# A change to a kernel

A Trainium2 kernel in raw Bass. Each change is traced through the code before it is run; then its result is given, and at the end why.

## The inputs

From the reference program:

~~~python
kernel_name = 'mk_conv_preact_d1_conv_nchw256_e9570a'
_drawn_inputs = setup_inputs
def setup_inputs(seed: int = 0):
    np.random.seed(seed)
    _w = jnp.asarray
    def _rec_inputs():
        import jax
        import jax.numpy as jnp
        _gk = jax.random.key(seed)
        x = -7.109e-05 + 0.9999 * jax.random.normal(jax.random.fold_in(_gk, 1), (16, 256, 128, 128), jnp.float32)
        return x
    x = _rec_inputs()
    def _L0_conv_setup():
        import jax, jax.numpy as jnp
        import numpy as np
        POS_IDX = np.array([0, 2, 4, 10, 14, 20, 22, 24])
        NEG_IDX = np.array([6, 7, 8, 11, 13, 16, 17, 18])
        def _build_rpdc_kernel(weight):
            C = weight.shape[0]
            w = weight.reshape(C, 1, 9)
            tap = w[:, :, 1:]
            buf = jnp.zeros((C, 1, 25), dtype=weight.dtype)
            buf = buf.at[:, :, POS_IDX].set(tap)
            buf = buf.at[:, :, NEG_IDX].set(-tap)
            return buf.reshape(C, 1, 5, 5)
        key = jax.random.key(seed)
        kx, kw = jax.random.split(key)
        x = jax.random.normal(kx, (16, 256, 128, 128), dtype=jnp.float32)
        weight = jax.random.normal(kw, (256, 1, 3, 3), dtype=jnp.float32) * 0.1
        return {'x': x, 'weight': weight}
    _L0_conv_all = _L0_conv_setup()
    _L0_conv_in = {k: v for k, v in _L0_conv_all.items() if k in ('weight', )}
    del _L0_conv_all
    return {
        "x": x,
        "L0_conv_weight": _L0_conv_in["weight"],
    }
def setup_inputs(seed=0):
    import zlib
    import numpy as np
    out = dict(_drawn_inputs(seed))
    spreads = {}
    factors = {}
    for name, (base, spread) in spreads.items():
        noise = np.random.default_rng([zlib.crc32(name.encode()), seed]).standard_normal(out[name].shape)
        drawn = base * np.exp(spread * noise) if base else spread * noise
        out[name] = jnp.asarray(drawn.astype(out[name].dtype))
    for name, factor in factors.items():
        out[name] = (out[name] * factor).astype(out[name].dtype)
    return out
~~~

## The kernel

This version passes the check below.

~~~python
from contextlib import ExitStack
import numpy as np
import concourse.bass as bass
from concourse import mybir
F32 = mybir.dt.float32
ALU = mybir.AluOpType
ACT = mybir.ActivationFunctionType
P = 128
BLK = 32
QR = P // BLK
HP = P // 2
HALO = 2
OUTW = BLK - 2 * HALO
TAPS = 8
PERIOD = 5
DIAGS = 5 + QR - 1
NJ = DIAGS * PERIOD
TURNS = NJ // (2 * QR)
CG = 8
QB = 4
QUADS = 4
SLOTS = 5
ZR = 4
PAIRS = CG // 2
RING = 4
EPS = 1e-5
POS = [0, 2, 4, 10, 14, 20, 22, 24]
NEG = [6, 7, 8, 11, 13, 16, 17, 18]
QUADRANTS = (0, 2, 1, 3)
EVENT = 1
AHEAD = 3
CROSSED = 4
WIDES = 4
CROSSINGS = 2
def preact_conv(nc, x, taps, band_mask, out):
    B, C, H, W = x.shape
    G = C // CG
    assert H == P and B // QB == QUADS
    T = G * QUADS
    PITCH = W + HALO
    NBLK = -(-(QB * PITCH - HALO) // OUTW)
    WP = NBLK * OUTW
    UP = QB * PITCH
    IS = BLK + 2
    WIDE = NBLK - CROSSED
    REPS = -(-OUTW // PERIOD)
    N_ALL = CG * H * W
    ZEROS = 3 + 2 * SLOTS
    ULEN = (CG - 1) * UP + (NBLK - 1) * OUTW + BLK
    x_q = x.rearrange("(k b) (g c) (i q) w -> g k b q i c w", b=QB, c=CG, q=QR)
    out_q = out.rearrange("(k b) (g c) (i q) w -> g k b q i c w", b=QB, c=CG, q=QR)
    with ExitStack() as ctx:
        def sb(name, shape, dt=F32):
            return ctx.enter_context(nc.sbuf_tensor(name, shape, dt))
        def sem(name):
            return ctx.enter_context(nc.semaphore(name))
        xt = sb("xt", [P, SLOTS, CG, WP])
        u = sb("u", [P, 2, ULEN])
        patches = sb("patches", [P, RING, 2 * NBLK, IS])
        z = sb("z", [P, ZR, NBLK, BLK])
        unused = sb("unused", [P, CG, W])
        bands = sb("bands", [P, CG, DIAGS, BLK])
        periods = sb("periods", [P, C, NJ])
        mask = sb("mask", [P, REPS * PERIOD])
        ones = sb("ones", [P, P])
        eps = sb("eps", [P, 1])
        spare = sb("spare", [P, 1])
        sums = sb("sums", [P, 2, QB])
        minus_mean = sb("minus_mean", [P, SLOTS, QB])
        root = sb("root", [P, QB])
        inverse = sb("inverse", [P, QB])
        scale = sb("scale", [P, QB])
        shift = sb("shift", [P, QB])
        scratch = xt[:, SLOTS - 1].rearrange("p c w -> p (c w)")[:, 0:TURNS * 2 * P + C]
        tap_rows = [slice(q * BLK, q * BLK + TAPS) for q in range(QR)]
        wide = ctx.enter_context(nc.psum_tensor("wide", [P, WIDES, 512], F32))
        crossed = ctx.enter_context(nc.psum_tensor("crossed", [P, CROSSINGS, 512], F32))
        totals = ctx.enter_context(nc.psum_tensor("totals", [P, 512 // QB, QB], F32))
        stat = ctx.enter_context(nc.psum_tensor("stat", [P, 512 // QB, QB], F32))
        var, mean_p, half_p, ratio_p = (stat[:, j, :] for j in range(4))
        loaded = [[sem(f"loaded{k}_{b}") for b in range(QB)] for k in range(SLOTS)]
        stored = [sem(f"stored{b}") for b in range(QB)]
        consts_in = sem("consts_in")
        ones_set = sem("ones_set")
        zeros_set = sem("zeros_set")
        bands_zeroed = sem("bands_zeroed")
        period_made = [sem(f"period_made{q}") for q in range(QR)]
        period_kept = sem("period_kept")
        band_made = sem("band_made")
        sum_made = sem("sum_made")
        square_made = sem("square_made")
        totals_made = sem("totals_made")
        mean_made = sem("mean_made")
        root_made = sem("root_made")
        inverse_made = sem("inverse_made")
        half_made = sem("half_made")
        ratio_made = sem("ratio_made")
        scale_made = sem("scale_made")
        shift_made = sem("shift_made")
        u_made = sem("u_made")
        patches_made = sem("patches_made")
        lower_wide = sem("lower_wide")
        lower_crossed = sem("lower_crossed")
        wide_made = sem("wide_made")
        crossed_made = sem("crossed_made")
        wide_kept = sem("wide_kept")
        total_begun = sem("total_begun")
        z_made = sem("z_made")
        added = sem("added")
        def image(j, b):
            return xt[:, j % SLOTS, :, b * PITCH:b * PITCH + W]
        def u_image(buf, b):
            first = u[:, buf, HALO + b * PITCH:HALO + b * PITCH + 1]
            return bass.AP(tensor=first.tensor, offset=first.offset, ap=[first.ap[0], [UP, CG], [1, W]])
        block = ctx.enter_context(nc.Block())
        def in_steps(engine, quads, front, step, back):
            for t in range(front):
                quads(t, t)
            assert (T - front - back) % step == 0
            with engine.Fori(0, (T - front - back) // step) as i:
                for j in range(step):
                    quads(i * step + (front + j), front + j)
            for t in range(T - back, T):
                quads(t, t)
        def load(engine, t, b):
            for q in QUADRANTS:
                engine.dma_start(image(t, b)[q * BLK:(q + 1) * BLK], x_q[t // QUADS, t % QUADS, b, q])\
                    .then_inc(loaded[t % SLOTS][b], 16)
        def store_half(engine, b, half):
            c = slice(half * CG // 2, (half + 1) * CG // 2)
            for q in QUADRANTS:
                engine.dma_start(out_q[G - 1, QUADS - 1, b, q][:, c], image(T - 1, b)[q * BLK:(q + 1) * BLK, c])\
                    .then_inc(stored[b], 16)
        @block.sync
        def _(sp):
            def reload(t, b):
                if t + SLOTS < T:
                    sp.wait_ge(stored[b], (t + 1) * 16 * QR)
                    load(sp, t + SLOTS, b)
            def store(t, b):
                sp.wait_ge(added, (t + 1) * CG)
                for q in QUADRANTS:
                    sp.dma_start(out_q[t // QUADS, t % QUADS, b, q], image(t, b)[q * BLK:(q + 1) * BLK])\
                        .then_inc(stored[b], 16)
            for t in range(SLOTS):
                if t == SLOTS - 1:
                    for q in range(QR):
                        sp.wait_ge(period_made[q], 2 * TURNS)
                for b in range(QB):
                    if t > 0 or b % 2 == 0:
                        load(sp, t, b)
            for t in range(T - 1):
                store(t, 0)
                store(t, 1)
                store(t, 2)
                reload(t, 0)
                store(t, 3)
                reload(t, 1)
                reload(t, 2)
                reload(t, 3)
            for half in range(2):
                sp.wait_ge(added, (T - 1) * CG + (half + 1) * CG // 2)
                for b in range(QB if half == 0 else QB // 2):
                    store_half(sp, b, half)
            for b in range(QB):
                sp.wait_ge(stored[b], (T + 1) * 16 * QR)
        @block.tensor
        def _(pe):
            lower, upper = slice(0, HP), slice(HP, P)
            halves = (lower, upper)
            def weights(c, rows, shift, half):
                e = QR * (1 - shift) - HALO + 2 * half
                return bands[rows, c, e:e + 2, :]
            def moving(j, c, rows, shift):
                pair = patches[:, (j * PAIRS + c // 2) % RING].rearrange("p (c n) i -> p c n i", c=2)
                return pair[rows, c % 2, :, 1 + shift:1 + shift + BLK]
            def to_wide(j, c, rows, shift, half, start=False, stop=False):
                return nc.tensor.matmul(
                    wide[halves[half], (j * CG + c) % WIDES, 0:WIDE * BLK], weights(c, rows, shift, half),
                    moving(j, c, rows, shift)[:, 0:WIDE], start=start, stop=stop)
            def to_crossed(j, c, rows, shift, half, start=False, stop=False):
                at = c % 2 * CROSSED * BLK
                return nc.tensor.matmul(
                    crossed[halves[1 - half], (j * PAIRS + c // 2) % CROSSINGS, at:at + CROSSED * BLK],
                    weights(c, rows, shift, half), moving(j, c, rows, shift)[:, WIDE:NBLK],
                    start=start and c % 2 == 0, stop=stop and c % 2 == 1, skip_group_check=True)
            def channel(n, j, c, between=None):
                lead = n < T * CG if isinstance(n, int) else True
                late = 1 <= n <= T * CG if isinstance(n, int) else True
                later = 2 <= n if isinstance(n, int) else True
                one, two = ((j, c - d) if c >= d else (j - 1, c - d + CG) for d in (1, 2))
                if lead:
                    to_wide(j, c, lower, 0, 1, start=True)
                if late:
                    pe.wait_ge(lower_wide, n)
                    pe.nop(nofuse=True)
                    to_wide(*one, upper, 0, 0)
                if lead:
                    to_wide(j, c, lower, 0, 0, start=True)
                if late:
                    to_wide(*one, upper, 0, 1, stop=True)
                if lead:
                    to_wide(j, c, lower, 1, 1).then_inc(lower_wide, 1)
                if late:
                    to_wide(*one, upper, -1, 0, stop=True).then_inc(wide_made, 1)
                if between is not None:
                    between(lower)
                if lead:
                    if c % 2 == 0 and not (isinstance(n, int) and n < 4):
                        pe.wait_ge(z_made, n - 2)
                        pe.nop(nofuse=True)
                    to_crossed(j, c, lower, 0, 1, start=True)
                if later:
                    pe.wait_ge(lower_crossed, n - c % 2)
                    pe.nop(nofuse=True)
                    to_crossed(*two, upper, 0, 0)
                if lead:
                    to_crossed(j, c, lower, 1, 1)
                if later:
                    to_crossed(*two, upper, -1, 0, stop=True)
                if lead:
                    to_crossed(j, c, lower, 0, 0, start=True).then_inc(lower_crossed, 1)
                if later:
                    to_crossed(*two, upper, 0, 1, stop=True).then_inc(crossed_made, 1)
                if between is not None:
                    between(upper)
            def total(rows, what, n):
                if rows == upper:
                    pe.wait_ge(total_begun, n)
                    pe.nop(nofuse=True)
                for half in range(2):
                    mm = nc.tensor.matmul(totals[halves[half], what, :], ones[rows, 0:HP], sums[rows, what, :],
                                          start=rows == lower, stop=rows == upper)
                mm.then_inc(total_begun if rows == lower else totals_made, 1)
            def quads(t, j):
                first = isinstance(t, int) and t == 0
                last = isinstance(t, int) and t == T - 1
                what = slice(0, 1) if isinstance(t, int) and t == T - 2 else slice(0, 2)
                def statistics(rows):
                    if rows == lower:
                        pe.wait_ge(square_made, (t + 2) * QB)
                        if what.stop == 2:
                            pe.wait_ge(sum_made, (t + 3) * QB)
                            pe.nop(nofuse=True)
                    total(rows, what, t + 4)
                for c in range(CG):
                    pairs = t * PAIRS + c // 2
                    if first:
                        pe.wait_ge(band_made, c + 1)
                        pe.nop(nofuse=True)
                    elif j % QUADS == 0 or not isinstance(t, int):
                        pe.wait_ge(added, (t - 1) * CG + c + 2)
                    if c % 2 == 0:
                        pe.wait_ge(patches_made, pairs + 1)
                        if not (first and c // 2 < 2):
                            pe.wait_ge(wide_kept, pairs - 1)
                    pe.nop(nofuse=True)
                    channel(t * CG + c, j, c, statistics if c == EVENT and not last else None)
            pe.wait_ge(consts_in, 16 * (QR + 1))
            for turn in range(TURNS):
                for k in range(2):
                    for q in range(QR):
                        if turn > 0 and k == 0:
                            pe.wait_ge(period_kept, (turn - 1) * QR + q + 1)
                        chosen = scratch[tap_rows[q], (turn * 2 + k) * P:(turn * 2 + k + 1) * P]
                        nc.tensor.matmul(wide[:, q, k * C:(k + 1) * C], chosen, scratch[tap_rows[q], TURNS * 2 * P:TURNS * 2 * P + C],
                                         start=True, stop=True).then_inc(period_made[q], 1)
                if turn == 2:
                    pe.wait_ge(ones_set, 2)
                    pe.wait_ge(sum_made, QB)
                    total(lower, slice(1, 2), 1)
                    total(upper, slice(1, 2), 1)
            pe.wait_ge(square_made, QB)
            total(lower, slice(0, 1), 2)
            total(upper, slice(0, 1), 2)
            pe.wait_ge(sum_made, 2 * QB)
            total(lower, slice(1, 2), 3)
            total(upper, slice(1, 2), 3)
            pe.wait_ge(period_kept, NJ // 2)
            pe.wait_ge(zeros_set, ZEROS)
            in_steps(pe, quads, 2, 2, 2)
            for n in range(2):
                channel(T * CG + n, T, n)
        @block.scalar
        def _(act):
            def sum_x(t, j, b):
                act.wait_ge(loaded[j % SLOTS][b], ((t - j) // SLOTS + j // SLOTS + 1) * 16 * QR)
                if not isinstance(t, int) or t > 0:
                    act.wait_ge(totals_made, t + 1)
                if b > 0:
                    act.wait_ge(sum_made, t * QB + b)
                elif not isinstance(t, int) or t > 0:
                    act.wait_ge(square_made, t * QB)
                nc.scalar.activation(unused[:, :, :], image(j, b), ACT.Identity,
                                     accum_out=sums[:, 1, b:b + 1]).then_inc(sum_made, 1)
            def make_mean(t, j):
                act.wait_ge(totals_made, t + 1 if isinstance(t, int) and t == 0 else t + 2)
                nc.scalar.activation(minus_mean[:, j % SLOTS, :], totals[:, 1, :], ACT.Identity, scale=-1.0 / N_ALL)\
                    .then_inc(mean_made, 1)
            def squares(t, j, b):
                if b > 0:
                    act.wait_ge(square_made, t * QB + b)
                else:
                    act.wait_ge(mean_made, t + 1)
                    act.wait_ge(sum_made, t * QB + QB)
                nc.scalar.activation(unused[:, :, :], image(j, b), ACT.Square,
                                     bias=minus_mean[:, j % SLOTS, b:b + 1],
                                     accum_out=sums[:, 0, b:b + 1]).then_inc(square_made, 1)
            def take_root(t, j):
                act.wait_ge(totals_made, t + 2 if isinstance(t, int) and t == 0 else t + 3)
                if not isinstance(t, int) or t >= 1:
                    act.wait_ge(shift_made, t)
                nc.scalar.activation(var, totals[:, 0, :], ACT.Identity, bias=eps[:, :], scale=1.0 / N_ALL)\
                    .then_inc(root_made, 1)
                nc.scalar.activation(mean_p, minus_mean[:, j % SLOTS, :], ACT.Identity).then_inc(root_made, 1)
                nc.scalar.activation(root[:, :], totals[:, 0, :], ACT.Sqrt, bias=eps[:, :], scale=1.0 / N_ALL)\
                    .then_inc(root_made, 1)
            def normalize(t, j, b):
                act.wait_ge(shift_made, t + 1)
                if not isinstance(t, int) or t >= 2:
                    act.wait_ge(patches_made, (t - 1) * PAIRS)
                nc.scalar.activation(u_image(j % 2, b), image(j, b), ACT.Identity,
                                     scale=scale[:, b:b + 1], bias=shift[:, b:b + 1]).then_inc(u_made, 1)
            def after_event(t, j):
                left = T - 1 - t if isinstance(t, int) else T
                if left >= 1:
                    take_root(t + 1, j + 1)
                if left >= 2:
                    make_mean(t + 2, j + 2)
                    squares(t + 2, j + 2, 0)
                if left >= 1:
                    for b in range(QB):
                        normalize(t + 1, j + 1, b)
                if left >= 2:
                    for b in range(1, QB):
                        squares(t + 2, j + 2, b)
                if left >= 3:
                    for b in range(QB):
                        sum_x(t + 3, j + 3, b)
            for q in range(QR):
                act.dma_start(scratch[tap_rows[q]], taps[q]).then_inc(consts_in, 16)
            act.dma_start(mask[:, :], band_mask).then_inc(consts_in, 16)
            load(act, 0, 1)
            load(act, 0, 3)
            act.wait_ge(ones_set, 2)
            nc.scalar.activation(spare[:, :], ones[:, 0:1], ACT.Sqrt)
            for b in range(QB):
                sum_x(0, 0, b)
            make_mean(0, 0)
            for b in range(QB):
                squares(0, 0, b)
            take_root(0, 0)
            for b in range(QB):
                normalize(0, 0, b)
            make_mean(1, 1)
            for b in range(QB):
                squares(1, 1, b)
            in_steps(act, after_event, 5, 2 * SLOTS, 3)
            act.wait_ge(added, T * CG)
            for b in range(QB // 2, QB):
                store_half(act, b, 1)
        @block.gpsimd
        def _(pool):
            nc.gpsimd.memset(bands[:, :, :, :], 0.0).then_inc(bands_zeroed, 1)
            def band(t, g, c):
                if not isinstance(t, int) or t > 0:
                    pool.wait_ge(crossed_made, (t - 1) * CG + c + 1)
                made = bands[:, c, :, 0:REPS * PERIOD].rearrange(
                    "p e (a r) -> p e a r", r=PERIOD)
                weights = periods[:, :, :].rearrange("p (g c) j -> p g c j", c=CG)[:, g, c, :].rearrange(
                    "p (e r) -> p e r", r=PERIOD).unsqueeze(2).broadcast_to([P, DIAGS, REPS, PERIOD])
                where = mask[:, :].rearrange("p (a r) -> p a r", r=PERIOD).unsqueeze(1).broadcast_to(
                    [P, DIAGS, REPS, PERIOD])
                nc.gpsimd.tensor_tensor(made, where, weights, ALU.mult).then_inc(band_made, 1)
            def add(t, j, c):
                pool.wait_ge(z_made, (t * PAIRS + c // 2) * 2 + 2)
                result = xt[:, j % SLOTS, c, :].rearrange("p (n w) -> p n w", w=OUTW)
                nc.gpsimd.tensor_tensor(result, result, z[:, c % ZR, :, 0:OUTW], ALU.add).then_inc(added, 1)
            def quads(t, j):
                for c in range(CG):
                    add(t, j, c)
                    if j % QUADS == QUADS - 1 and not (isinstance(t, int) and t == T - 1):
                        band(t + 1, (t - j) // QUADS + (j + 1) // QUADS, c)
            pool.wait_ge(consts_in, 16 * (QR + 1))
            pool.wait_ge(period_kept, NJ // 2)
            pool.wait_ge(bands_zeroed, 1)
            for c in range(CG):
                band(0, 0, c)
            pool.wait_ge(zeros_set, ZEROS)
            in_steps(pool, quads, QUADS, QUADS * SLOTS, QUADS)
        @block.vector
        def _(dve):
            def scale_of(t):
                dve.wait_ge(root_made, t * 3 + 3)
                nc.vector.reciprocal(inverse[:, :], root[:, :]).then_inc(inverse_made, 1)
                dve.wait_ge(inverse_made, t + 1)
                nc.vector.scalar_tensor_tensor(out=half_p, in0=var, scalar=-0.5, in1=inverse[:, :],
                                               op0=ALU.mult, op1=ALU.mult).then_inc(half_made, 1)
                dve.wait_ge(half_made, t + 1)
                nc.vector.tensor_tensor(ratio_p, half_p, inverse[:, :], ALU.mult).then_inc(ratio_made, 1)
                dve.wait_ge(ratio_made, t + 1)
                nc.vector.scalar_tensor_tensor(out=scale[:, :], in0=ratio_p, scalar=1.5, in1=inverse[:, :],
                                               op0=ALU.add, op1=ALU.mult).then_inc(scale_made, 1)
                dve.wait_ge(scale_made, t + 1)
                nc.vector.tensor_tensor(shift[:, :], mean_p, scale[:, :], ALU.mult).then_inc(shift_made, 1)
            def to_patches(t, j, p):
                n = t * PAIRS + p
                if not isinstance(t, int) or n >= RING:
                    dve.wait_ge(crossed_made, (n - RING) * 2 + 2)
                if p == 0:
                    dve.wait_ge(u_made, t * QB + QB)
                first = u[:, j % 2, p * 2 * UP:p * 2 * UP + 1]
                src = bass.AP(tensor=first.tensor, offset=first.offset,
                              ap=[first.ap[0], [UP, 2], [OUTW, NBLK], [1, BLK]])
                nc.vector.transpose(patches[:, (j * PAIRS + p) % RING, :, 1:1 + BLK], src).then_inc(patches_made, 1)
            def from_wide(t, p):
                n = t * PAIRS + p
                dve.wait_ge(wide_made, 2 * n + 2)
                if not isinstance(t, int) or n >= 2:
                    dve.wait_ge(added, 2 * n - 2)
                at = 2 * p % ZR
                nc.vector.transpose(z[:, at:at + 2, 0:WIDE, :], wide[:, 2 * p % WIDES:2 * p % WIDES + 2, 0:WIDE * BLK])\
                    .then_inc(wide_kept, 1)
            def from_crossed(t, p):
                n = t * PAIRS + p
                dve.wait_ge(crossed_made, 2 * n + 2)
                at = 2 * p % ZR
                for to, of in ((slice(0, HP), slice(HP, P)), (slice(HP, P), slice(0, HP))):
                    made = crossed[of, p % CROSSINGS, 0:2 * CROSSED * BLK].rearrange("p (c n) -> p c n", c=2)
                    nc.vector.transpose(z[to, at:at + 2, WIDE:NBLK, :], made).then_inc(z_made, 1)
            def quads(t, j):
                last = isinstance(t, int) and t == T - 1
                for p in range(PAIRS):
                    ahead = p + AHEAD
                    if p > 0 or not (isinstance(t, int) and t == 0):
                        from_crossed(t - (p == 0), (p - 1) % PAIRS)
                    if p == 0 and not last:
                        scale_of(t + 1)
                    from_wide(t, p)
                    if not (last and ahead >= PAIRS):
                        to_patches(t + ahead // PAIRS, j + ahead // PAIRS, ahead % PAIRS)
            nc.vector.memset(ones[:, :], 1.0).then_inc(ones_set, 1)
            nc.vector.memset(eps[:, :], EPS).then_inc(ones_set, 1)
            first = u[:, :, 0:1]
            nc.vector.memset(bass.AP(tensor=first.tensor, offset=first.offset,
                                     ap=[first.ap[0], [ULEN, 2], [PITCH, CG * QB + 1], [1, HALO]]), 0.0)\
                .then_inc(zeros_set, 1)
            nc.vector.memset(u[:, :, CG * UP + HALO:ULEN], 0.0).then_inc(zeros_set, 1)
            nc.vector.memset(patches[:, :, :, 0:IS:IS - 1], 0.0).then_inc(zeros_set, 1)
            def clear_gaps(k):
                gaps = xt[:, k, :, 0:(QB - 1) * PITCH].rearrange("p c (b w) -> p c b w", w=PITCH)
                nc.vector.memset(gaps[:, :, :, W:PITCH], 0.0).then_inc(zeros_set, 1)
                nc.vector.memset(xt[:, k, :, (QB - 1) * PITCH + W:WP], 0.0).then_inc(zeros_set, 1)
            def sum_of(t, b):
                dve.wait_ge(loaded[t][b], 16 * QR)
                dve.wait_ge(totals_made, 2 * t - 1)
                nc.vector.tensor_reduce(sums[:, 1, b:b + 1], image(t, b), mybir.AxisListType.XY, ALU.add)\
                    .then_inc(sum_made, 1)
            for k in range(SLOTS - 1):
                clear_gaps(k)
            for turn in range(TURNS):
                for q in range(QR):
                    dve.wait_ge(period_made[q], turn * 2 + 2)
                    at = (turn * QR + q) * 2
                    made = wide[:, q, 0:2 * C].rearrange("p (j c) -> p c j", j=2)
                    nc.vector.tensor_copy(periods[:, :, at:at + 2], made).then_inc(period_kept, 1)
            clear_gaps(SLOTS - 1)
            sum_of(1, 0)
            scale_of(0)
            for b in range(1, QB):
                sum_of(1, b)
            sum_of(2, 0)
            dve.wait_ge(zeros_set, ZEROS)
            for p in range(AHEAD):
                to_patches(0, 0, p)
            for b in range(1, QB):
                sum_of(2, b)
            in_steps(dve, quads, 1, 2, 1)
            from_crossed(T - 1, PAIRS - 1)
def tap_selection():
    s = np.zeros((TAPS, DIAGS, PERIOD, QR, BLK), np.float32)
    for e in range(DIAGS):
        for r in range(PERIOD):
            for q in range(QR):
                d = e - q
                if not 0 <= d < 5:
                    continue
                for wi in range(BLK):
                    at = 5 * (4 - d) + (wi - r) % PERIOD
                    if at in POS:
                        s[POS.index(at), e, r, q, wi] = 1.0
                    if at in NEG:
                        s[NEG.index(at), e, r, q, wi] = -1.0
    return s.reshape(TAPS, TURNS, QR, 2, P).transpose(2, 0, 1, 3, 4).reshape(QR, TAPS, TURNS * 2 * P)
def band_positions():
    m = np.zeros((QR, BLK, -(-OUTW // PERIOD) * PERIOD), np.float32)
    for wi in range(BLK):
        m[:, wi, max(0, wi - 2 * HALO):min(OUTW, wi + 1)] = 1.0
    return m.reshape(P, -1)
def kernel(x, L0_conv_weight):
    import numpy as _np
    import concourse.bacc as _bacc
    from concourse import mybir as _mybir
    from concourse.bass_utils import run_bass_kernel_spmd as _run
    nc = _bacc.Bacc("TRN2", target_bir_lowering=False, num_devices=1)
    arrays = {
        "x_dram": _np.ascontiguousarray(x),
        "taps_dram": _np.concatenate([
            tap_selection(),
            _np.repeat(_np.asarray(L0_conv_weight).reshape(-1, TAPS + 1)[:, 1:].T[None], QR, axis=0)], axis=2),
        "band_mask_dram": band_positions(),
    }
    args = [nc.dram_tensor(n, a.shape, _mybir.dt.from_np(a.dtype), kind="ExternalInput").ap()
            for n, a in arrays.items()]
    out = nc.dram_tensor("out_dram", arrays["x_dram"].shape, _mybir.dt.float32, kind="ExternalOutput").ap()
    preact_conv(nc, *args, out)
    r = _run(nc, [arrays], core_ids=[0])
    return r.results[0]["out_dram"]
~~~

## The check

Each version is built for the chip and then run in the instruction-level simulator with its race detector on. The run must end, and the outputs must be finite and agree with the reference within bounds. A version can fail by a data race, a semaphore race, a deadlock, NaN or inf, wrong values, a read of memory that it has not written, or a refusal by the build. The simulator fills memory that was never written with NaN and refuses most reads of bytes that still belong to an earlier tile.

## Change 1, to the kernel above

~~~diff
--- before.py
+++ after.py
@@ -27,8 +27,9 @@
 POS = [0, 2, 4, 10, 14, 20, 22, 24]
 NEG = [6, 7, 8, 11, 13, 16, 17, 18]
 QUADRANTS = (0, 2, 1, 3)
-EVENT = 1
-AHEAD = 3
+ROOT_EVENT = 0
+MEAN_EVENT = 3
+AHEAD = 2
 CROSSED = 4
 WIDES = 4
 CROSSINGS = 2
@@ -191,6 +192,8 @@
                 one, two = ((j, c - d) if c >= d else (j - 1, c - d + CG) for d in (1, 2))
                 if lead:
                     to_wide(j, c, lower, 0, 1, start=True)
+                if between is not None:
+                    between(c, upper)
                 if late:
                     pe.wait_ge(lower_wide, n)
                     pe.nop(nofuse=True)
@@ -204,7 +207,7 @@
                 if late:
                     to_wide(*one, upper, -1, 0, stop=True).then_inc(wide_made, 1)
                 if between is not None:
-                    between(lower)
+                    between(c, lower)
                 if lead:
                     if c % 2 == 0 and not (isinstance(n, int) and n < 4):
                         pe.wait_ge(z_made, n - 2)
@@ -222,8 +225,6 @@
                     to_crossed(j, c, lower, 0, 0, start=True).then_inc(lower_crossed, 1)
                 if later:
                     to_crossed(*two, upper, 0, 1, stop=True).then_inc(crossed_made, 1)
-                if between is not None:
-                    between(upper)
             def total(rows, what, n):
                 if rows == upper:
                     pe.wait_ge(total_begun, n)
@@ -235,14 +236,19 @@
             def quads(t, j):
                 first = isinstance(t, int) and t == 0
                 last = isinstance(t, int) and t == T - 1
-                what = slice(0, 1) if isinstance(t, int) and t == T - 2 else slice(0, 2)
-                def statistics(rows):
-                    if rows == lower:
-                        pe.wait_ge(square_made, (t + 2) * QB)
-                        if what.stop == 2:
+                def statistics(c, rows):
+                    at = c if rows == lower else c - 1
+                    if at == ROOT_EVENT:
+                        if rows == lower:
+                            pe.wait_ge(square_made, (t + 2) * QB)
+                            pe.nop(nofuse=True)
+                        total(rows, slice(0, 1), 2 * t + 4)
+                    if at == MEAN_EVENT and not (isinstance(t, int) and t == T - 2):
+                        if rows == lower:
+                            pe.wait_ge(root_made, (t + 2) * 3)
                             pe.wait_ge(sum_made, (t + 3) * QB)
                             pe.nop(nofuse=True)
-                    total(rows, what, t + 4)
+                        total(rows, slice(1, 2), 2 * t + 5)
                 for c in range(CG):
                     pairs = t * PAIRS + c // 2
                     if first:
@@ -255,7 +261,7 @@
                         if not (first and c // 2 < 2):
                             pe.wait_ge(wide_kept, pairs - 1)
                     pe.nop(nofuse=True)
-                    channel(t * CG + c, j, c, statistics if c == EVENT and not last else None)
+                    channel(t * CG + c, j, c, statistics if not last else None)
             pe.wait_ge(consts_in, 16 * (QR + 1))
             for turn in range(TURNS):
                 for k in range(2):
@@ -286,7 +292,7 @@
             def sum_x(t, j, b):
                 act.wait_ge(loaded[j % SLOTS][b], ((t - j) // SLOTS + j // SLOTS + 1) * 16 * QR)
                 if not isinstance(t, int) or t > 0:
-                    act.wait_ge(totals_made, t + 1)
+                    act.wait_ge(totals_made, 2 * t - 1)
                 if b > 0:
                     act.wait_ge(sum_made, t * QB + b)
                 elif not isinstance(t, int) or t > 0:
@@ -294,7 +300,7 @@
                 nc.scalar.activation(unused[:, :, :], image(j, b), ACT.Identity,
                                      accum_out=sums[:, 1, b:b + 1]).then_inc(sum_made, 1)
             def make_mean(t, j):
-                act.wait_ge(totals_made, t + 1 if isinstance(t, int) and t == 0 else t + 2)
+                act.wait_ge(totals_made, 2 * t + 1)
                 nc.scalar.activation(minus_mean[:, j % SLOTS, :], totals[:, 1, :], ACT.Identity, scale=-1.0 / N_ALL)\
                     .then_inc(mean_made, 1)
             def squares(t, j, b):
@@ -307,7 +313,7 @@
                                      bias=minus_mean[:, j % SLOTS, b:b + 1],
                                      accum_out=sums[:, 0, b:b + 1]).then_inc(square_made, 1)
             def take_root(t, j):
-                act.wait_ge(totals_made, t + 2 if isinstance(t, int) and t == 0 else t + 3)
+                act.wait_ge(totals_made, 2 * t + 2)
                 if not isinstance(t, int) or t >= 1:
                     act.wait_ge(shift_made, t)
                 nc.scalar.activation(var, totals[:, 0, :], ACT.Identity, bias=eps[:, :], scale=1.0 / N_ALL)\
@@ -321,22 +327,22 @@
                     act.wait_ge(patches_made, (t - 1) * PAIRS)
                 nc.scalar.activation(u_image(j % 2, b), image(j, b), ACT.Identity,
                                      scale=scale[:, b:b + 1], bias=shift[:, b:b + 1]).then_inc(u_made, 1)
-            def after_event(t, j):
+            def round(t, j):
                 left = T - 1 - t if isinstance(t, int) else T
-                if left >= 1:
-                    take_root(t + 1, j + 1)
-                if left >= 2:
-                    make_mean(t + 2, j + 2)
-                    squares(t + 2, j + 2, 0)
                 if left >= 1:
                     for b in range(QB):
                         normalize(t + 1, j + 1, b)
                 if left >= 2:
-                    for b in range(1, QB):
+                    make_mean(t + 2, j + 2)
+                    for b in range(QB):
                         squares(t + 2, j + 2, b)
                 if left >= 3:
-                    for b in range(QB):
+                    for b in range(QB - 1):
                         sum_x(t + 3, j + 3, b)
+                if left >= 2:
+                    take_root(t + 2, j + 2)
+                if left >= 3:
+                    sum_x(t + 3, j + 3, QB - 1)
             for q in range(QR):
                 act.dma_start(scratch[tap_rows[q]], taps[q]).then_inc(consts_in, 16)
             act.dma_start(mask[:, :], band_mask).then_inc(consts_in, 16)
@@ -355,7 +361,8 @@
             make_mean(1, 1)
             for b in range(QB):
                 squares(1, 1, b)
-            in_steps(act, after_event, 5, 2 * SLOTS, 3)
+            take_root(1, 1)
+            in_steps(act, round, 5, 2 * SLOTS, 3)
             act.wait_ge(added, T * CG)
             for b in range(QB // 2, QB):
                 store_half(act, b, 1)
@@ -436,9 +443,9 @@
                         from_crossed(t - (p == 0), (p - 1) % PAIRS)
                     if p == 0 and not last:
                         scale_of(t + 1)
-                    from_wide(t, p)
                     if not (last and ahead >= PAIRS):
                         to_patches(t + ahead // PAIRS, j + ahead // PAIRS, ahead % PAIRS)
+                    from_wide(t, p)
             nc.vector.memset(ones[:, :], 1.0).then_inc(ones_set, 1)
             nc.vector.memset(eps[:, :], EPS).then_inc(ones_set, 1)
             first = u[:, :, 0:1]
~~~

### Trace

1. Hunks in order.
   - Constants: `EVENT` becomes `ROOT_EVENT = 0` and `MEAN_EVENT = 3`; `AHEAD` goes from 3 to 2.
   - `channel`: `between(c, upper)` moves from the end of the channel to just after its first `to_wide`; `between(c, lower)` keeps its place. Touches the `totals` bank and `total_begun`.
   - `quads` on PE: the one two-column total per tile becomes a column-0 total and a column-1 total. Waits on `square_made`, `root_made`, `sum_made`.
   - ACT thresholds on `totals_made` are renumbered in `sum_x`, `make_mean`, `take_root`.
   - `after_event` becomes `round`, with `take_root(t + 2)` near its end; `take_root(1, 1)` joins the prologue.
   - DVE: `to_patches` goes before `from_wide` in each trip.

2. Numbering of `totals_made`. The PE prologue issues total 1 (sums of tile 0), 2 (squares of 0), 3 (sums of 1). In tile t, ROOT is number 2t+4 and covers the squares of t+1, since it waits `square_made >= (t+2)*QB`; MEAN is 2t+5 and covers the sums of t+2. So the mean of k is total 2k+1 and the root of k is 2k+2: k=0 gives 1, 2; k=1 gives 3, 4; k=2 gives 5, 6; k=T-1=127 gives 255, 256. `make_mean` waits `2 * t + 1` and `take_root` waits `2 * t + 2`. MEAN is skipped at T-2, whose number would belong to tile T. Total 256 is ROOT at t=126, which is not `last`. `total_begun` uses the same n, one increment per lower half. The numbers agree.

3. Do the upper halves all get issued? `at = c - 1` for upper puts ROOT's at c=1 and MEAN's at c=4, both inside the same tile. At c=0 upper gives at=-1, nothing. No half spills into the last tile or the two closing `channel` calls.

4. Can the open group in `totals` be damaged? The bank is 512 fp32, one whole bank. Between ROOT lower at (t,0) and ROOT upper at (t,1) PE writes only `crossed` and `wide`, which are other banks. MEAN's `start` clears bits of the whole bank, but the Trainium skill (PSUM page) says bits are cleared and not data, and column 0's group ended earlier. The sum is kept.

5. Do different row tiles hit that bank together? Upper after lower: `total_begun >= n`. MEAN lower after ROOT upper: `pe.wait_ge(root_made, (t + 2) * 3)`, and those increments come from `take_root(t+1)`, which itself waited `totals_made >= 2t+4`. The next ROOT lower waits for the squares of that tile, which follow `mean_made`, which follows the MEAN total. Ordered on every pair.

6. PE write against ACT read of `totals`, a bank conflict if unordered. ACT reads column 0 twice in `take_root`; all three `root_made` increments of tile t+1 are counted before MEAN writes. ACT reads column 1 in `make_mean(t+2)`; the following ROOT waits `square_made >= (t+3)*QB`, and `squares(t+2, 0)` waits `mean_made`. In the prologue, total 3 waits `sum_made >= 8`, and DVE issues `scale_of(0)`, which waits `root_made >= 3`, before `sum_of(1, 1)`. Total 4 waits for `squares(1)`, after the mean of 1. No overlap remains.

7. Buffer `sums`. `squares(t+2)` rewrites column 0 after totals 2t+5, later than ROOT 2t+4, which read it. `sum_x(t+3)` rewrites column 1 after `2 * (t+3) - 1 = 2t+5`, the MEAN that read it. The first such call is `sum_x(3)`, after total 5. Mixed DVE and ACT increments on `sum_made`: DVE's sums end at 12, total 5 needs 12, and ACT's next sum needs total 5. No wait can be met by a foreign increment.

8. Buffers `unused`, `root`, `stat`. Does moving `take_root` lose an order? `squares(t+2, 0)` still waits `sum_made` for `sum_x(t+2, 3)`, the last writer of `unused`; `sum_x(t+3, 3)` waits `sum_made` for b=2. `take_root(t+2)` waits `shift_made >= t+2`, so `scale_of(t+1)` has finished with `root` and the `stat` bank. Its `minus_mean` slot was written before `squares` by way of `mean_made`.

9. `scale` and `shift`: could `scale_of(t+2)` overwrite them before `normalize(t+1)` reads? DVE reaches `scale_of(t+2)` in tile t+1, after the p=2 trip of tile t, whose `to_patches` waits `u_made >= (t+2)*4`, that is, all four of `normalize(t+1)`. For t=0, the prologue's `to_patches(0,0,0)` waits `u_made >= 4` before `scale_of(1)`. Covered.

10. Deadlock, first trip. ACT stops in `take_root(1)` for totals 4; DVE stops in `scale_of(1)` for `root_made >= 6`. PE needs only pair 0 for channels 0 and 1, and two pairs were made in the prologue; ROOT lower needs `square_made >= 8`, done by `squares(1)`. Channel 1 starts, the upper half is issued, total 4 arrives. Roots reach 6, DVE moves on: pair 2, then `from_wide(0,0)`, needing `wide_made >= 2` from channel 2, which has pair 1. MEAN lower at channel 3 needs roots 6 and sums 12, both there. Total 5 follows in channel 4, for which pair 2 exists.

11. Deadlock, middle tile t. DVE p=0 first waits `crossed_made >= 8t`, full channel (t,1). That channel needs pair 4t, made at p=2 of t-1, and squares of t+1, from ACT's `round(t-1)`: `normalize(t)` (shift made in DVE tile t-1), mean total 2t+3 (PE tile t-1), squares. Then `sum_x(t+2, 0..2)` needs tile t+2 loaded, which needs tile t-3 stored; that is finished work upstream. `take_root(t+1)` then gets 2t+4. MEAN at (t,3) waits `sum_x(t+2, 3)`, issued just after that root. No loop closes.

12. Does `AHEAD = 2` with the swap starve `from_wide(t,p)`? It needs `wide_made` 8t+2p+2, so channel pair 4t+p+1, whose patches DVE made one trip earlier. That channel's `wide_kept` need is pair 4t+p-1, already kept. `to_patches` of pair 4t+p+2 waits `crossed_made` for pair 4t+p-2, drained at the previous trip or before. `from_wide`'s `added` 2n-2 needs z of pair n-2, already evacuated. At the last tile, p=0 and p=1 make pairs 2 and 3; p=2,3 make none. All pairs appear exactly once.

13. The end of `round`: at T-4 the last `sum_x(T-1)`; at T-3 `make_mean`, `squares`, `take_root` of T-1; at T-2 `normalize(T-1)`. Loop count (128-5-3)/10 = 12 exactly. Register arithmetic such as `2 * t + 4` has the form of `2 * n + 2` on a loop value already in `from_wide`.

14. Forecast. No fault was found. The riskiest new access is MEAN's write into the `totals` bank while ACT may still read roots there; `pe.wait_ge(root_made, (t + 2) * 3)` closes it. The nearest thing to a cycle, root against PE channel 1 and DVE's `scale_of`, opens because channel 1 needs nothing from the blocked DVE trip. The version should pass.

Verdict before the run: it passes the check (chance of passing: 88 in 100).

### Result

The version passed the check. It also gave the right result on a Trainium2 chip.

## Why change 1 passed

A near version failed with a data race:

~~~text
PsumBankConflict: PSUM bank conflict (core 0): PE WRITE(totals) and the earlier Activation READ(totals) both use PSUM bank 6, partitions 0-31, and nothing orders them: the earlier instruction is Activation instruction #38 and engine PE is only synchronized with Activation instructions through #35.
Prior Instruction I-6438 : ACT Activation out=[dt.float32@root_set:[[4, 128], [1, 4]]] in=[dt.float32@totals_set:[[512, 128], [1, 4]], dt.float32@eps_set:[[1, 128], [1, 1]], 0.00000762939453125, 0] func=ActivationFunctionType.Sqrt  update:S[root_made]++1
[cut]
~~~

From that version to this one:

~~~diff
--- before.py
+++ after.py
@@ -246,4 +246,5 @@
                     if at == MEAN_EVENT and not (isinstance(t, int) and t == T - 2):
                         if rows == lower:
+                            pe.wait_ge(root_made, (t + 2) * 3)
                             pe.wait_ge(sum_made, (t + 3) * QB)
                             pe.nop(nofuse=True)
~~~

The riskiest place is the `totals` bank. MEAN now writes column 1 by itself while ACT's `take_root` reads column 0 of the same bank. The message states the rule: a PE write and an Activation read of one bank need an order between them. The PSUM page says the same of bank and quadrant, disjoint columns included.

The line that gives the order is `pe.wait_ge(root_made, (t + 2) * 3)`, the only line that differs from the near version. Without it, MEAN in tile 0 waits only `sum_made >= 12`. ACT makes the first four of those sums, and DVE's `sum_of(1, b)` and `sum_of(2, b)` make the other eight, so nothing waits for `take_root(1, 1)`.

The message fits this. If ACT's 13 DMA starts and its activations are counted from 1, #35 is the last square of tile 1, which ROOT's `square_made >= 8` covers. #38 is then the Sqrt of `take_root(1, 1)`. The counting scheme is inferred, but the quoted Sqrt of `totals` into `root` fits it.

With the line, PE waits for `root_made >= 6` there. In later tiles `sum_made` counts an ACT sum issued after the roots, so the first trip is the exposed one.

The trace in hindsight. The forecast was right, and step 6 decided it: it pairs MEAN's write with `take_root`'s reads and closes on the `root_made` wait, the very line the near version lacks.

One detail in step 8 is false for t=0: "`sum_made` for `sum_x(t+2, 3)`, the last writer of `unused`". Tile 2 is summed by DVE's `sum_of`, which does not write `unused`. The last writer is `squares(1, 1, 3)`, ordered through `square_made >= 8`, totals 4 and 5, and `make_mean(2)`.

The other counts hold on recount: totals 2k+1 and 2k+2, the last total 256, and 12 loop trips. The pass settles the deadlock doubts of steps 10 to 12 for the simulator, and the chip run also gave the right result.

To carry over. When one PSUM total is split into two writes at different times, check each write against every other engine's reads of the whole bank, and do the first trip separately where another engine raises the semaphore that gives the order later.
